# A change to a kernel

A Trainium2 kernel in Tile for eight cores. Each change is traced through the code before it is run; then its result is given, and at the end why.

## The inputs

From the reference program:

~~~python
kernel_name = 'mk_vit_tower_cls_d1_tok_img768_r4_ffe6b0'
~~~

The reference program's inputs, by name, type and shape, before any split over the cores:

~~~text
x: bfloat16 [8, 3, 128, 128]
cls_tok: bfloat16 [1, 1, 192]
L0_tok_W: bfloat16 [768, 192]
L0_tok_b: bfloat16 [192]
L0_tok_positions: bfloat16 [1, 192, 14, 14]
L0_tok_cls_embedding: bfloat16 [1, 1, 192]
L0_attn_Wqr: bfloat16 [192, 192]
L0_attn_Wqi: bfloat16 [192, 192]
L0_attn_Wkr: bfloat16 [192, 192]
L0_attn_Wki: bfloat16 [192, 192]
L0_attn_Wv: bfloat16 [192, 192]
L0_ffn_attn_q: bfloat16 [4, 192, 768]
L0_ffn_attn_k: bfloat16 [4, 192, 768]
L0_ffn_attn_v: bfloat16 [4, 192, 768]
L0_ffn_attn_o: bfloat16 [4, 768, 192]
L0_ffn_ffn_wi: bfloat16 [4, 192, 768]
L0_ffn_ffn_wo: bfloat16 [4, 768, 192]
L0_ffn_ln1: bfloat16 [4, 192]
L0_ffn_ln2: bfloat16 [4, 192]
L0_ffn_ln_f: bfloat16 [192]
L0_ffn_rel_emb: bfloat16 [32, 12]
L0_ffn_gate_w: bfloat16 [2, 192, 8]
L0_ffn_moe_w1: bfloat16 [2, 8, 192, 768]
L0_ffn_moe_w2: bfloat16 [2, 8, 768, 192]
~~~

## The kernel

This version passes the check below.

~~~python
import ml_dtypes
import numpy as np
import concourse.bass as bass
from concourse import mybir
BF = mybir.dt.bfloat16
F32 = mybir.dt.float32
AF = mybir.ActivationFunctionType
OP = mybir.AluOpType
AX = mybir.AxisListType
ET = mybir.EngineType
N = 66
D = 192
H = 12
L = 4
E = 8
FF = 768
NEG_BUCKETS = [0, 1, 2, 3, 4, 5, 6, 7, 8, 8, 8, 8, 9, 9, 9, 9, 10, 10, 10, 10, 10, 10, 10] + [11] * 9 + [12] * 14 + [13] * 18 + [14] * 2
POS_BUCKETS = [0] + [b + 16 for b in NEG_BUCKETS[1:]]
def input_shard_spec():
    return {"x": (("core_a", "core_b", "hbm"), None, None, None)}
def _consts():
    oh = np.zeros((32, 262), np.float32)
    for i in range(131):
        d = i - 65
        b = POS_BUCKETS[d] if d >= 0 else NEG_BUCKETS[-d]
        oh[b, i] = 1.0
        oh[b, 131 + 130 - i] = 1.0
    c = np.zeros((128, 268), np.float32)
    c[:, 0:128] = np.eye(128)
    for j in range(N):
        c[j, 128 + N - 1 - j] = 1.0
    c[0, 194] = 1.0
    c[1, 195] = 1.0
    c[2, 196 : 194 + N] = 1.0
    c[0:N, 260:268] = np.arange(8)
    return c.astype(ml_dtypes.bfloat16), oh.astype(ml_dtypes.bfloat16)
def kernel(tc, ins, outs):
    nc = tc.nc
    out = outs[0]
    cst_np, oh_np = _consts()
    cst_d = nc.inline_tensor(cst_np, name="cst")
    oh_d = nc.inline_tensor(oh_np, name="oh")
    idf_d = nc.inline_tensor(np.eye(96, 128, dtype=np.float32), name="idf")
    scr = nc.dram_tensor("bias_scr", [12, 262], BF)
    with (
        tc.tile_pool(name="w", bufs=1) as wp,
        tc.tile_pool(name="lw", bufs=3) as lwp,
        tc.tile_pool(name="mw", bufs=8) as mwp,
        tc.tile_pool(name="sb", bufs=2) as sp,
        tc.tile_pool(name="ph", bufs=1, space=bass.MemoryType.PSUM) as php,
        tc.tile_pool(name="pa", bufs=7, space=bass.MemoryType.PSUM) as pap,
    ):
        with tc.manual_schedule(engines={ET.PE, ET.Activation, ET.DVE, ET.Pool, ET.SP}):
            mine = _body(tc, nc, ins, scr, cst_d, oh_d, idf_d, wp, lwp, mwp, sp, php, pap)
        every = mwp.tile([33, 8, 2 * D], BF, name="every", tag="w1")
        with tc.collective(replica_groups=[list(range(8))], shared_outs=[every[:]], sems=1) as cc:
            (recv,) = cc.sems
            inc = cc.remote_dma_broadcast_einops(every[:], mine[:], remote_sem=recv, repeat="R p f -> S p R f")
            cc.wait_inc(recv, inc, acquire=[every[:]])
        nc.sync.dma_start(out=out[:, :, :].rearrange("r (p s) f -> p r (s f)", s=2), in_=every[:])
def _body(tc, nc, ins, scr, cst_d, oh_d, idf_d, wp, lwp, mwp, sp, php, pap):
    V, S, G, T = nc.vector, nc.scalar, nc.gpsimd, nc.tensor
    def ps(shape, dt=F32):
        return pap.tile(shape, dt, name="pa", tag="pa")
    def wt(shape, name, dt=BF):
        return wp.tile(shape, dt, name=name)
    def st(shape, name, dt=F32):
        return sp.tile(shape, dt, name=name, tag=name)
    def mm(o, lhsT, rhs, start=False, stop=True):
        T.matmul(o, lhsT, rhs, start=start, stop=stop, skip_group_check=True)
    x2 = lwp.tile([96, 2, FF], BF, name="x2", tag="wv")[:].rearrange("p a b -> p (a b)")
    xin = ins["x"]
    def load_x(r, c, eng):
        eng.dma_start(
            out=x2[r * 48 + c * 16 : r * 48 + (c + 1) * 16, 8 - 8 * r : 1032 - 8 * r].rearrange("p (a w) -> p a w", a=8),
            in_=xin[0, c, :, :].rearrange("(a i) w -> i a w", i=16),
        )
    wtok_t = wt([96, 8 * D + 32], "wtok")
    wtok = wtok_t[:, 0 : 8 * D].rearrange("p (j d) -> p j d", d=D)
    wtv = ins["L0_tok_W"][:, :].rearrange("(p r j) d -> r p (j d)", j=8, r=2)
    cst = wt([128, 268], "cst_sb")
    posf = wt([96, 2, 14, 14], "posf")
    rows = wt([3, D], "rows")
    relb = wt([32, H], "relb")
    oh = wt([32, 262], "oh_sb")
    lnr = wt([9, D], "lnr")
    idf = wt([96, 128], "idf_sb", F32)
    aw = {nm: wt([96, 2, D], "aw" + nm) for nm in ("Wqr", "Wqi", "Wkr", "Wki", "Wv")}
    def load_aw(nm, eng):
        pat = "(c p) d -> p c d" if nm == "Wv" else "(p c) d -> p c d"
        eng.dma_start(out=aw[nm][:], in_=ins["L0_attn_" + nm][:, :].rearrange(pat, p=96))
    nc.sync.dma_start(out=wtok_t[:, 0 : 8 * D], in_=wtv)
    load_x(0, 2, G)
    load_x(1, 2, G)
    for c in range(2):
        load_x(0, c, nc.scalar)
        load_x(1, c, nc.sync)
    nc.sync.dma_start(out=posf[:], in_=ins["L0_tok_positions"][0].rearrange("(c p) a b -> p c a b", p=96))
    nc.scalar.dma_start(out=cst[:], in_=cst_d[:])
    G.dma_start(out=rows[0:1, :], in_=ins["cls_tok"][0, :, :])
    G.dma_start(out=rows[1:2, :], in_=ins["L0_tok_cls_embedding"][0, :, :])
    G.dma_start(out=rows[2:3, :], in_=ins["L0_tok_b"][:].unsqueeze(0))
    load_aw("Wkr", nc.sync)
    load_aw("Wki", nc.sync)
    load_aw("Wqr", nc.sync)
    load_aw("Wqi", nc.sync)
    load_aw("Wv", nc.sync)
    S.preload_act_table_set("natural_log_exp_and_others")
    G.dma_start(out=relb[:], in_=ins["L0_ffn_rel_emb"][:, :])
    G.dma_start(out=oh[:], in_=oh_d[:])
    G.dma_start(out=lnr[0:4, :], in_=ins["L0_ffn_ln1"][:, :])
    G.dma_start(out=lnr[4:8, :], in_=ins["L0_ffn_ln2"][:, :])
    G.dma_start(out=lnr[8:9, :], in_=ins["L0_ffn_ln_f"][:].unsqueeze(0))
    gw = {}
    def late_loads():
        G.dma_start(out=idf[:], in_=idf_d[:])
        for m in range(2):
            gw[2 * m + 1] = wt([96, 2, E], f"gw{m}")
            G.dma_start(out=gw[2 * m + 1][:], in_=ins["L0_ffn_gate_w"][m].rearrange("(c p) e -> p c e", p=96))
    wq, wk, wv, wo, wi, wf = [], [], [], [], [], []
    w1, w2 = {}, {}
    biasR = wt([N, H, N], "biasR")
    biasT = wt([N, H, N], "biasT")
    tb = wt([12, 262], "tb")
    def padded(pool, name, tag, n):
        t = pool.tile([128, n + 32], BF, name=name, tag=tag)
        G.memset(t[:, n : n + 32], 0.0)
        return t
    def load_layer(l):
        for lst, nm, key in ((wq, "wq", "attn_q"), (wk, "wk", "attn_k"), (wv, "wv", "attn_v")):
            t = lwp.tile([96, 2, FF], BF, name=f"{nm}{l}", tag=nm)
            nc.sync.dma_start(out=t[:], in_=ins["L0_ffn_" + key][l].rearrange("(c p) f -> p c f", p=96))
            lst.append(t)
        t = padded(lwp, f"wo{l}", "wo", 6 * D)
        nc.sync.dma_start(out=t[:, 0 : 6 * D].rearrange("p (t d) -> p t d", d=D), in_=ins["L0_ffn_attn_o"][l].rearrange("(t p) d -> p t d", p=128))
        wo.append(t)
        if l == 0:
            nc.sync.dma_start(out=scr[:, :], in_=tb[:])
        t = lwp.tile([96, 2, FF], BF, name=f"wi{l}", tag="wi")
        nc.sync.dma_start(out=t[:], in_=ins["L0_ffn_ffn_wi"][l].rearrange("(c p) f -> p c f", p=96))
        wi.append(t)
        t = padded(lwp, f"wf{l}", "wf", 6 * D)
        nc.sync.dma_start(out=t[:, 0 : 6 * D].rearrange("p (t x) -> p t x", t=3), in_=ins["L0_ffn_ffn_wo"][l].rearrange("(t p s) d -> p t (s d)", p=128, s=2))
        wf.append(t)
        if l == 0:
            scr_t = scr[:, :].tensor
            nc.sync.dma_start(out=biasR[:], in_=bass.AP(scr_t, 0, [[1, N], [262, H], [1, N]]))
            nc.sync.dma_start(out=biasT[:], in_=bass.AP(scr_t, 131, [[1, N], [262, H], [1, N]]))
    def load_moe(l):
        m = l // 2
        w1[l], w2[l] = [], []
        for e in range(0, E, 2):
            a = mwp.tile([96, 2, 2, FF], BF, name=f"w1_{m}_{e}", tag="w1")
            b = padded(mwp, f"w2_{m}_{e}", "w2", 12 * D)
            nc.sync.dma_start(out=a[:], in_=ins["L0_ffn_moe_w1"][m, e : e + 2].rearrange("e (c p) f -> p e c f", p=96))
            nc.sync.dma_start(out=b[:, 0 : 12 * D].rearrange("p (e t x) -> p e t x", e=2, t=3), in_=ins["L0_ffn_moe_w2"][m, e : e + 2].rearrange("e (t p s) d -> p e t (s d)", p=128, s=2))
            w1[l] += [a[:, 0], a[:, 1]]
            w2[l] += [b[:, 0 : 6 * D + 32], b[:, 6 * D : 12 * D + 32]]
    ident = cst[:, 0:128]
    i66 = cst[0:N, 0:N]
    i96 = cst[0:96, 0:96]
    anti = cst[0:N, 128 : 128 + N]
    sel = cst[0:3, 194 : 194 + N]
    ones_t = wt([128, 512], "ones")
    V.memset(ones_t[:], 1.0)
    ones = ones_t[0:96, 0:128]
    def bank():
        return ps([128, 512])
    def warm(n, t=None):
        t = t or bank()
        for _ in range(n):
            T.matmul(t[:], ones_t[:, 0:128], ones_t[:], start=True, stop=True)
    epst = {}
    for e_ in (1e-5, 1e-6, 1e-11, 1e-18):
        t = wt([128, 1], f"eps{len(epst)}", F32)
        V.memset(t[:], e_)
        epst[e_] = t
    kt0 = wt([128, 3, N], "kt0")
    vm = wt([N, 2, 672], "vm")
    V.memset(vm[:], 0.0)
    V.memset(wtok_t[:, 8 * D :], 0.0)
    ob = wt([N, 672], "ob")
    kbd = [wt([128, 6, 2, N], f"kbd{i}") for i in range(2)]
    vbd = [wt([N, 6, 4, 64], f"vbd{i}") for i in range(2)]
    e01 = wt([N, 2, 128], "e01")
    def late_consts():
        G.memset(ob[:], 0.0)
        G.memset(ob[:].rearrange("p (i w) -> p i w", w=112)[:, :, 0:16], 1.0)
        G.memset(e01[:], 0.0)
        G.memset(e01[:, 0, 0:64], 1.0)
        G.memset(e01[:, 1, 64:128], 1.0)
        for i in range(2):
            G.memset(kbd[i][:], 0.0)
            G.memset(vbd[i][:, :, 1:3, :], 0.0)
    posc = wt([96, 2, 14, 8], "posc")
    pcv = posc[:].rearrange("p c a (b g) -> p (c a) b g", g=4)
    pfv = posf[:].rearrange("p c a (b g) -> p (c a) b g", g=7)
    V.tensor_copy(out=pcv[:, :, :, 0:1], in_=pfv[:, :, :, 0:1])
    V.tensor_copy(out=pcv[:, :, :, 1:4], in_=pfv[:, :, :, 1:6:2])
    blk0 = mwp.tile([96, 4, 2, 384], BF, name="blk0", tag="w1")
    def headw(i):
        t = blk0[:, i].rearrange("p c (h w) -> p c h w", w=32)
        return t, t.rearrange("p c (t i) w -> p c i t w", i=4)
    wQ1, wQ1v = headw(0)
    wQ2, wQ2v = headw(1)
    wK1, wK1v = headw(2)
    wVT = blk0[:, 3, :, 0:D]
    def transp(nm):
        tp = ps([96, 2, D], BF)
        for c in range(2):
            for o in range(2):
                dst = tp[:, c, o * 96 : (o + 1) * 96]
                if nm != "Wv":
                    dst = tp[:, c].rearrange("p (h o d) -> p o h d", o=2, d=8)[:, o]
                T.transpose(dst, aw[nm][:, o, c * 96 : (c + 1) * 96], i96)
        return tp, tp[:].rearrange("p c (i t d) -> p c i t d", i=4, d=16)
    hT0_t = php.tile([128, 2, N], F32, name="hT", tag="hT")
    hT0 = hT0_t[0:96]
    warm(8)
    for j in range(8):
        for c in range(2):
            mm(hT0_t[:, c, 2:N], wtok_t[:, j * D + c * 96 : j * D + c * 96 + 128], x2[:, 8 + j : 8 + j + 1009 : 16], start=(j == 0 and c == 0))
    for c in range(2):
        pc = posc[:, c].rearrange("p (b a) g -> p b a g", a=7)
        ho = hT0[:, c, 2:N].rearrange("p (b a g) -> p b a g", a=4, g=8)
        mm(ho[:, :, 0, :], i96, pc[:, :, 0, :])
        mm(ho[:, :, 1:4, :], i96, pc[:, :, 1:6:2, :])
    for c in range(2):
        mm(hT0[:, c, :], rows[:, c * 96 : (c + 1) * 96], sel)
    def chain(ssum, parts, eps, scale, nm, cols=N):
        lg = st([parts, cols], "lg" + nm)
        S.activation(lg[:], ssum, AF.Ln, bias=epst[eps][0:parts, :], scale=scale)
        rs = st([parts, cols], "rs" + nm)
        S.activation(rs[:], lg[:], AF.Exp, scale=-0.5)
        return rs
    def mean_sub(hb, raw, dt, nm):
        ms = ps([128, N])
        for c in range(2):
            mm(ms[:], ones, hb[:, c, :], start=(c == 0))
        hc = st([96, 2, N], "hc" + nm, dt)
        V.scalar_tensor_tensor(hc[:], ms[0:96, :].unsqueeze(1).to_broadcast([96, 2, N]), -1.0 / D, raw[:], op0=OP.mult, op1=OP.add)
        return hc
    def sumsq(sq):
        ss = ps([128, N])
        for c in range(2):
            mm(ss[:], ones, sq[:, c, :], start=(c == 0))
        return ss
    sqp = wt([96, 2, 128], "sqp")
    V.memset(sqp[:], 0.0)
    def sums(sq_, with_col):
        ss = ps([128, N + 1])
        for c in range(2):
            mm(ss[:, 0:N], ones, sq_[:, c, 0:N], start=(c == 0))
        if with_col:
            for c in range(2):
                mm(ss[:, N : N + 1], sq_[:, c, :], ones[:, 0:1])
        return ss
    raw0 = sp.tile([96, 2, N], F32, name="raw0", tag="raw0", bufs=1)
    hb = st([96, 2, N], "hb", BF)
    V.tensor_copy(out=hb[:], in_=hT0)
    S.copy(raw0[:], hT0)
    def put(eng, dst, lo, src, neg=False):
        for c in range(2):
            o_, i_ = dst[:, c, :, :, lo : lo + 16], src[:, c]
            if neg:
                S.mul(o_, i_, -1.0)
            elif eng is S:
                S.copy(o_, i_)
            else:
                eng.tensor_copy(out=o_, in_=i_)
    _, tkr = transp("Wkr")
    put(V, wK1v, 0, tkr)
    _, tki = transp("Wki")
    put(S, wK1v, 16, tki)
    ms = ps([128, N])
    for c in range(2):
        mm(ms[:], ones, hb[:, c, :], start=(c == 0))
    msb = ms[0:96, :].unsqueeze(1).to_broadcast([96, 2, N])
    hcb = st([96, 2, N], "hca", BF)
    V.scalar_tensor_tensor(hcb[:], msb, -1.0 / D, raw0[:], op0=OP.mult, op1=OP.add)
    wb = bank()
    S.activation(sqp[:, :, 0:N], hcb[:], AF.Square)
    _, tqr = transp("Wqr")
    put(V, wQ1v, 0, tqr)
    put(S, wQ2v, 16, tqr, neg=True)
    _, tqi = transp("Wqi")
    warm(2, wb)
    ss = sums(sqp, True)
    put(V, wQ1v, 16, tqi)
    G.tensor_copy(out=wQ2[:, :, :, 0:16], in_=wQ1[:, :, :, 16:32])
    raw0c = sp.tile([96, 2, N], F32, name="raw0c", tag="raw0c", bufs=1)
    V.scalar_tensor_tensor(raw0c[:], msb, -1.0 / D, raw0[:], op0=OP.mult, op1=OP.add)
    rs1 = chain(ss[:], 128, 1e-5, 1.0 / D, "m", N + 1)
    rs, rsc = rs1[:, 0:N], rs1[0:N, N : N + 1]
    def proj(w, t, c):
        return w[:, c].rearrange("p h d -> p (h d)")[:, t * 128 : (t + 1) * 128]
    def project(w):
        p_ = ps([128, 3, N])
        for t in range(3):
            for c in range(2):
                mm(p_[:, t, :], proj(w, t, c), hcb[:, c, :], start=(t == 0 and c == 0))
        return p_
    q12 = wt([128, 6, N], "q12")
    k1p = project(wK1)
    q1p = project(wQ1)
    S.copy(q12[:, 0:3, :], q1p[:])
    V.tensor_tensor(kt0[:], k1p[:], rs.unsqueeze(1).to_broadcast([128, 3, N]), op=OP.mult)
    tb_ps = ps([12, 262])
    T.matmul(tb_ps[:], relb[:], oh[:], start=True, stop=True)
    tp, _ = transp("Wv")
    q2p = project(wQ2)
    S.copy(q12[:, 3:6, :], q2p[:])
    S.copy(tb[:], tb_ps[:])
    V.tensor_copy(out=wVT, in_=tp[:])
    load_layer(0)
    load_layer(1)
    load_moe(1)
    load_layer(2)
    lnw_f = wt([96, 2, 9], "lnw_f", F32)
    pr = [ps([N, 2, 3, N]) for _ in range(4)]
    for g in range(2):
        for o in range(2):
            for t in range(3):
                for i_ in range(2 * g, 2 * g + 2):
                    r = slice(i_ * 32, i_ * 32 + 32)
                    mm(pr[i_][:, o, t, :], q12[r, 3 * o + t, :], kt0[r, t, :], start=(o == 0 and t == 0))
    v0p = ps([N, D])
    for c in range(2):
        mm(v0p[:], hcb[:, c, :], wVT[:, c, :], start=(c == 0))
    zs_ = [st([N, 2, 3, N], "s2") for _ in range(2)]
    s1s = []
    for i_ in range(3):
        s1 = sp.tile([N, 2, 3, N], F32, name="s1", tag="s1", bufs=3)
        S.activation(s1[:], pr[i_][:], AF.Square, scale=rsc)
        s1s.append(s1)
    s3 = sp.tile([N, 2, 3, N], F32, name="s3", tag="s3", bufs=1)
    V.tensor_scalar_mul(s3[:], pr[3][:], rsc)
    s1s.append(s3)
    def zsum(i_, eng):
        eng.tensor_tensor(zs_[i_ // 2][:, i_ % 2], s1s[i_][:, 0], s1s[i_][:, 1], op=OP.add)
    zsum(0, G)
    late_consts()
    late_loads()
    V.tensor_tensor(s3[:], s3[:], s3[:], op=OP.mult)
    zsum(1, V)
    zsum(3, V)
    zsum(2, V)
    zt = [z[:].rearrange("p i t q -> p (i t) q") for z in zs_]
    for c in range(2):
        V.tensor_scalar_mul(
            vm[:, c, :].rearrange("p (i w) -> p i w", w=112)[:, :, 0:16],
            v0p[:, c * 96 : (c + 1) * 96].rearrange("p (i d) -> p i d", d=16),
            rsc,
        )
    lzs, mxl, sds = [], [], []
    for g in range(2):
        lz = sp.tile([N, 6, N], F32, name="lz", tag="s1", bufs=3)
        S.activation(lz[:], zt[g], AF.Ln, bias=epst[1e-18][0:N, :], scale=0.0625)
        ml = st([N, 6], "ml")
        V.tensor_reduce(ml[:], lz[:], axis=AX.X, op=OP.max)
        lzs.append(lz)
        mxl.append(ml)
    for g in range(2):
        S.activation(zt[g], lzs[g][:], AF.Exp, scale=0.5)
        mx = st([N, 6], "mx")
        S.activation(mx[:], mxl[g][:], AF.Exp, scale=0.5)
        sd = st([N, 6, N], "sd", BF)
        V.tensor_tensor(sd[:], zt[g], mx[:].unsqueeze(2).to_broadcast([N, 6, N]), op=OP.subtract)
        sds.append(sd)
    wb = bank()
    warm(14, wb)
    lnp = ps([96, 2, 10], BF)
    for c in range(2):
        T.transpose(lnp[:, c, 0:9], lnr[:, c * 96 : (c + 1) * 96], ident[0:9, 0:9])
    V.tensor_copy(out=lnw_f[:], in_=lnp[:, :, 0:9])
    iota8 = wt([N, 8], "iota8", F32)
    V.tensor_copy(out=iota8[:], in_=cst[0:N, 260:268])
    h1 = wt([96, 2, N], "h1", F32)
    hb = st([96, 2, N], "hb", BF)
    tqs = []
    for g in range(2):
        tq = ps([N, 6, N], BF)
        for j in range(6):
            T.transpose(tq[:, j, :], sds[g][:, j, :], i66)
        tqs.append(tq)
        warm(1, wb)
    pts = []
    for g in range(2):
        pt = st([N, 6, N], "pt", BF)
        S.activation(pt[:], tqs[g][:], AF.Exp)
        pts.append(pt)
    cnb = st([96, 2, N], "hb", BF)
    h1c = sp.tile([96, 2, N], F32, name="h1c", tag="h1c", bufs=1)
    for g in range(2):
        pt = pts[g]
        sm = ps([128, N])
        for j in range(6):
            mm(sm[:], ob[:, j * 96 : j * 96 + 128], pt[:, j, :], start=(j == 0))
        cx = ps([128, N])
        for j in range(6):
            mm(cx[:], vm[:, g, j * 96 : j * 96 + 128], pt[:, j, :], start=(j == 0))
        lg = st([96, N], "lg0")
        S.activation(lg[:], sm[0:96, :], AF.Ln)
        rc = st([96, N], "rc0")
        S.activation(rc[:], lg[:], AF.Exp, scale=-1.0)
        V.tensor_tensor(cnb[:, g, :], cx[0:96, :], rc[:], op=OP.mult)
        V.tensor_tensor(h1c[:, g, :], cnb[:, g, :], raw0c[:, g, :], op=OP.add)
        G.tensor_tensor(h1[:, g, :], cnb[:, g, :], raw0[:, g, :], op=OP.add)
    warm(3, wb)
    hc = mean_sub(cnb, h1c, F32, "b")
    hT_t = php.tile([128, 2, N], F32, name="hT", tag="hT")
    hT = hT_t[0:96]
    hres = wt([96, 2, N], "hres", F32)
    h1T = wt([33, 2, D], "h1T", F32)
    def lnb(col):
        return lnw_f[:, :, col : col + 1].to_broadcast([96, 2, N])
    def bc(rs, n, parts=128):
        return rs[0:parts, :].unsqueeze(1).to_broadcast([parts, n, N])
    def up(w, nx, t, pst, n_, start):
        for c in range(2):
            mm(pst[:, n_, :], w[:, c, t * 128 : (t + 1) * 128], nx[:, c, :], start=(start and c == 0))
    def upf(w, nx, t, pst, n_, start):
        o = (t // 2) * 256 + t % 2
        for c in range(2):
            mm(pst[:, n_, :], w[:, c, o : o + 255 : 2], nx[:, c, :], start=(start and c == 0))
    def down(w, act, t, n_):
        for c in range(2):
            mm(hT_t[:, c, :], w[:, t * D + c * 96 : t * D + c * 96 + 128], act[:, n_, :])
    def downf(w, act, t, n_):
        for c in range(2):
            o = t * D + c * 96
            mm(hT_t[:, c, :], w[:, o : o + 128], act[:, n_, :])
    for l in range(L):
        src = hc[:] if l == 0 else hT
        kb, vb = kbd[l % 2], vbd[l % 2]
        sq = st([96, 2, N], "sq", BF)
        S.activation(sq[:], src, AF.Square)
        hw = st([96, 2, N], "hw", BF)
        V.tensor_tensor(hw[:], src, lnb(l), op=OP.mult)
        qp0, kp0 = ps([128, 3, N]), ps([128, 3, N])
        sb0 = ps([128, 7, N])
        ss = sb0[:, 6, :]
        sps = [sb0[0:N, 0:6, :], ps([N, 6, N])[:]]
        stp = [ps([N, 6, N]) for _ in range(2)]
        qp1 = ps([128, 3, N])
        for g in range(2):
            mm(sps[g], anti, biasR[:, g * 6 : (g + 1) * 6, :], start=True)
        if l == 0:
            warm(2, wb)
        for c in range(2):
            mm(ss, ones, sq[:, c, :])
        for t in range(3):
            up(wq[l], hw, t, qp0, t, t == 0)
        for t in range(3):
            up(wk[l], hw, t, kp0, t, t == 0)
        for t in range(3):
            up(wq[l], hw, 3 + t, qp1, t, t == 0)
        if l == 0:
            rs = chain(ss, 128, 1e-11, (1.0 + 1e-6) / D, "")
            rln = chain(ss[0:96, :], 96, 1e-5, 1.0 / D, "n")
        else:
            rs = chain(ss, 128, 1e-6, 1.0 / D, "")
        nx = st([96, 2, N], "nx", BF)
        G.tensor_tensor(nx[:], hw[:], bc(rs, 2, 96), op=OP.mult)
        if l == 0:
            G.tensor_tensor(hres[:], hc[:], bc(rln, 2, 96), op=OP.mult)
        q = st([128, 6, N], "q", BF)
        V.tensor_tensor(q[:, 0:3, :], qp0[:], bc(rs, 3), op=OP.mult)
        for hh in range(2):
            hs = slice(hh * 64, (hh + 1) * 64)
            V.tensor_tensor(kb[hs, 0:3, hh, :], kp0[hs], rs[hs, :].unsqueeze(1).to_broadcast([64, 3, N]), op=OP.mult)
        V.tensor_tensor(q[:, 3:6, :], qp1[:], bc(rs, 3), op=OP.mult)
        for g in range(2):
            mm(stp[g][:], anti, biasT[:, g * 6 : (g + 1) * 6, :], start=True)
        kp1 = ps([128, 3, N])
        for t in range(3):
            up(wk[l], nx, 3 + t, kp1, t, t == 0)
        for hh in range(2):
            hs = slice(hh * 64, (hh + 1) * 64)
            S.copy(kb[hs, 3:6, hh, :], kp1[hs])
        def scores(g):
            for j in range(3):
                t = 3 * g + j
                mm(sps[g][:, 2 * j : 2 * j + 2, :], q[:, t, :], kb[:, t])
            for j in range(6):
                h = g * 6 + j
                mm(stp[g][:, j, :], kb[:, h // 2, h % 2, :], q[:, h // 2, :])
            ng = st([N, 6], "ng", BF)
            V.tensor_reduce(ng[:], sps[g], axis=AX.X, op=OP.max, negate=True)
            return ng
        def vproj(f, vp, c):
            mm(vp[:], nx[:, c, :], wv[l][:, c, f * 384 : (f + 1) * 384], start=(c == 0))
        def vevac(f, vp, cp):
            cp(vb[:, f * 3 : (f + 1) * 3, 0:4:3, :], vp[:])
        def probs(g, ng):
            for j in range(6):
                mm(stp[g][:, j, :], ng[:, j : j + 1].to_broadcast([N, N]), i66)
            pt = st([N, 6, N], "pt", BF)
            S.activation(pt[:], stp[g][:], AF.Exp)
            return pt
        ngs = [scores(0), scores(1)]
        vp0 = ps([N, 3, 2, 64])
        vproj(0, vp0, 0)
        pts = [probs(0, ngs[0])]
        vproj(0, vp0, 1)
        pts.append(probs(1, ngs[1]))
        vevac(0, vp0, V.tensor_copy)
        vp1 = ps([N, 3, 2, 64])
        vproj(1, vp1, 0)
        vproj(1, vp1, 1)
        vevac(1, vp1, V.tensor_copy)
        if l == 0:
            T.matmul(hT_t[:], idf[:], hres[:], start=True, stop=True, skip_group_check=True)
        lgs = []
        for g in range(2):
            sm = ps([128, 3, N])
            ptv = pts[g][:].rearrange("p (t a) q -> p t a q", a=2)
            for a in range(2):
                mm(sm[:], e01[:, a, :], ptv[:, :, a, :], start=(a == 0))
            lg = sp.tile([128, 3, N], F32, name="lg2", tag="s1", bufs=3)
            S.activation(lg[:], sm[:], AF.Ln)
            lgs.append(lg)
        css, cxs = [], []
        for g in range(2):
            cx = ps([128, 3, N])
            for j in range(6):
                h = g * 6 + j
                a = h % 2
                mm(cx[:, j // 2, :], vb[:, h // 2, 2 * a : 2 * a + 2, :].rearrange("p a d -> p (a d)"), pts[g][:, j, :], start=(j == 0))
            cxs.append(cx)
        for g in range(2):
            rc = sp.tile([128, 3, N], F32, name="rc2", tag="s2")
            S.activation(rc[:], lgs[g][:], AF.Exp, scale=-1.0)
            cs = st([128, 3, N], "cs", BF)
            V.tensor_tensor(cs[:], cxs[g][:], rc[:], op=OP.mult)
            css.append(cs)
        if l == 2:
            hp_ = ps([33, 2, D])
            for s_ in range(2):
                for c in range(2):
                    T.matmul(hp_[:, s_, c * 96 : (c + 1) * 96], h1[:, c, s_ : N : 2], idf[:, 0:96], start=(s_ == 0 and c == 0), stop=True, skip_group_check=True)
            S.copy(h1T[:], hp_[:])
        wb = bank()
        for g in range(2):
            if g == 0 and l != 2:
                warm(2 if l else 3, wb)
            for j in range(3):
                down(wo[l], css[g], g * 3 + j, j)
        moe = l in (1, 3)
        sq = sqp if moe else st([96, 2, N], "sq", BF)
        S.activation(sq[:, :, 0:N], hT, AF.Square)
        ha = st([128, 6, N], "ha", BF)
        hw = st([96, 2, N], "hw", BF)
        V.tensor_tensor(hw[:], hT, lnb(4 + l), op=OP.mult)
        if not moe:
            ss = ps([128, N])
            hps = [ps([128, 3, N]) for _ in range(2)]
            warm(1, wb)
            for c in range(2):
                mm(ss[:], ones, sq[:, c, :], start=(c == 0))
            for t in range(3):
                upf(wi[l], hw, t, hps[0], t, t == 0)
            rs = chain(ss[:], 128, 1e-6, 1.0 / D, "")
            for t in range(3):
                upf(wi[l], hw, 3 + t, hps[1], t, t == 0)
            for g in range(2):
                V.scalar_tensor_tensor(ha[:, 3 * g : 3 * g + 3, :], hps[g][:, 0:3, :], 0.0, bc(rs, 3), op0=OP.max, op1=OP.mult)
            warm(2, wb)
            for t in range(6):
                downf(wf[l], ha, t, t)
            if l == 0:
                load_layer(3)
                load_moe(3)
            continue
        warm(2, wb)
        ss = sums(sqp, True)
        hps = [ps([128, 3, N]) for _ in range(2)]
        gp = ps([N, E])
        for c in range(2):
            mm(gp[:], hw[:, c, :], gw[l][:, c, :], start=(c == 0))
        for g in range(2):
            for t in range(3):
                upf(wi[l], hw, 3 * g + t, hps[g], t, t == 0)
        rs1 = chain(ss[:], 128, 1e-6, 1.0 / D, "m", N + 1)
        rs, rsc = rs1[:, 0:N], rs1[0:N, N : N + 1]
        nx = st([96, 2, N], "nx", BF)
        t8 = st([N, 8], "t8")
        V.max(t8[:], gp[:])
        dl = st([N, 1], "dl")
        V.tensor_tensor(dl[:], t8[:, 1:2], t8[:, 0:1], op=OP.subtract)
        ix = st([N, 8], "ix", mybir.dt.uint32)
        V.max_index(ix[:], t8[:], gp[:])
        V.tensor_tensor(nx[:], hw[:], bc(rs, 2, 96), op=OP.mult)
        ex = st([N, 1], "ex")
        S.activation(ex[:], dl[:], AF.Exp, scale=rsc)
        S.preload_act_table_set("gelu_and_others")
        ixf = st([N, 2], "ixf")
        G.tensor_copy(out=ixf[:], in_=ix[:, 0:2])
        m0 = st([N, E], "m0")
        G.tensor_scalar(m0[:], iota8[:], ixf[:, 0:1], None, op0=OP.is_equal)
        m1 = st([N, E], "m1")
        G.tensor_scalar(m1[:], iota8[:], ixf[:, 1:2], None, op0=OP.is_equal)
        cwb = sp.tile([128, E, N], BF, name="cwb", tag="cwb", bufs=1)
        cw = st([N, E], "cw", BF)
        ges = {}
        def gelu(e, src):
            ge = sp.tile([128, 6, N], BF, name="ge", tag="ge", bufs=5)
            S.activation(ge[:], src[:], AF.Gelu)
            ges[e] = ge
        def w1mm(e, raw=None):
            hp = ps([128, 6, N])
            for t in range(6):
                upf(w1[l][e], nx if raw is None else raw, t, hp, t, t == 0)
            if raw is None:
                gelu(e, hp)
            return hp
        def w2e(e):
            gg = sp.tile([128, 6, N], BF, name="gg", tag="gg", bufs=3)
            V.tensor_tensor(gg[:], ges[e][:], cwb[:, e, :].unsqueeze(1).to_broadcast([128, 6, N]), op=OP.mult)
            for t in range(6):
                downf(w2[l][e], gg, t, t)
        def relu_scaled(g):
            V.scalar_tensor_tensor(ha[:, 3 * g : 3 * g + 3, :], hps[g][:], 0.0, bc(rs, 3), op0=OP.max, op1=OP.mult)
        def cwmm(f):
            cp = ps([128, 4, N])
            for e in range(4):
                mm(cp[:, e, :], cw[:, f * 4 + e : f * 4 + e + 1].to_broadcast([N, 128]), i66, start=(e == 0))
            return cp
        hp0 = w1mm(0, hw)
        w1mm(1)
        relu_scaled(0)
        den = st([N, 1], "den")
        V.tensor_scalar_add(den[:], ex[:], 1.0)
        relu_scaled(1)
        rcp = st([N, 1], "rcp")
        V.reciprocal(rcp[:], den[:])
        cwu = st([N, E], "cwu")
        V.scalar_tensor_tensor(cwu[:], m1[:], ex[:], m0[:], op0=OP.mult, op1=OP.add)
        V.tensor_scalar_mul(cw[:], cwu[:], rcp[:])
        zs = sp.tile([128, 6, N], F32, name="zs", tag="s1", bufs=3)
        V.tensor_tensor(zs[:], hp0[:], bc(rs, 6), op=OP.mult)
        w1mm(2)
        gelu(0, zs)
        for t in range(6):
            downf(wf[l], ha, t, t)
        V.tensor_copy(out=cwb[:, 0:4, :], in_=cwmm(0)[:])
        w1mm(3)
        cp1 = cwmm(1)
        w1mm(4)
        nxt = 5
        for i_, e in enumerate((1, 2, 0, 3, 4, 5, 6, 7)):
            w2e(e)
            if i_ == 1:
                V.tensor_copy(out=cwb[:, 4:8, :], in_=cp1[:])
            if i_ >= 1 and nxt < E:
                w1mm(nxt)
                nxt += 1
                if nxt == E:
                    S.preload_act_table_set("natural_log_exp_and_others")
    sq = st([96, 2, N], "sq", BF)
    S.activation(sq[:], hT, AF.Square)
    fo = sp.tile([96, 2, N], BF, name="fo", tag="fb")
    V.tensor_tensor(fo[:], hT, lnb(8), op=OP.mult)
    ss = ps([33, 2])
    for s_ in range(2):
        for c in range(2):
            mm(ss[:, s_ : s_ + 1], sq[:, c, s_ : N : 2], ones[:, 0:1], start=(s_ == 0 and c == 0))
    ot = ps([33, 2, D], BF)
    for s_ in range(2):
        for c in range(2):
            T.transpose(ot[:, s_, c * 96 : (c + 1) * 96], fo[:, c, s_ : N : 2], i96)
    rs = chain(ss[:], 33, 1e-6, 1.0 / D, "f", 2)
    mine = wt([33, 2 * D], "mine")
    for s_ in range(2):
        V.scalar_tensor_tensor(mine[:, s_ * D : (s_ + 1) * D], ot[:, s_, :], rs[:, s_ : s_ + 1], h1T[:, s_, :], op0=OP.mult, op1=OP.add)
    return mine
~~~

## The check

Each version is built for the chip and then run in the instruction-level simulator with its race detector on. The run must end, and the outputs must be finite and agree with the reference within bounds. A version can fail by a data race, a semaphore race, a deadlock, NaN or inf, wrong values, a read of memory that it has not written, or a refusal by the build. The simulator fills memory that was never written with NaN and refuses most reads of bytes that still belong to an earlier tile. Tile gives a tile its slot at its first write; tiles of one tag take their slots in the order in which the code first writes them, while other ready work may be reordered; a deadlock over slots is found when the kernel is built.

## Change 1, to the kernel above

~~~diff
--- before.py
+++ after.py
@@ -117,6 +117,7 @@
         for m in range(2):
             gw[2 * m + 1] = wt([96, 2, E], f"gw{m}")
             G.dma_start(out=gw[2 * m + 1][:], in_=ins["L0_ffn_gate_w"][m].rearrange("(c p) e -> p c e", p=96))
+    late_loads()
     wq, wk, wv, wo, wi, wf = [], [], [], [], [], []
     w1, w2 = {}, {}
     biasR = wt([N, H, N], "biasR")
@@ -180,7 +181,6 @@
     V.memset(vm[:], 0.0)
     V.memset(wtok_t[:, 8 * D :], 0.0)
     ob = wt([N, 672], "ob")
-    kbd = [wt([128, 6, 2, N], f"kbd{i}") for i in range(2)]
     vbd = [wt([N, 6, 4, 64], f"vbd{i}") for i in range(2)]
     e01 = wt([N, 2, 128], "e01")
     def late_consts():
@@ -190,7 +190,6 @@
         G.memset(e01[:, 0, 0:64], 1.0)
         G.memset(e01[:, 1, 64:128], 1.0)
         for i in range(2):
-            G.memset(kbd[i][:], 0.0)
             G.memset(vbd[i][:, :, 1:3, :], 0.0)
     posc = wt([96, 2, 14, 8], "posc")
     pcv = posc[:].rearrange("p c a (b g) -> p (c a) b g", g=4)
@@ -340,7 +339,6 @@
         eng.tensor_tensor(zs_[i_ // 2][:, i_ % 2], s1s[i_][:, 0], s1s[i_][:, 1], op=OP.add)
     zsum(0, G)
     late_consts()
-    late_loads()
     V.tensor_tensor(s3[:], s3[:], s3[:], op=OP.mult)
     zsum(1, V)
     zsum(3, V)
@@ -432,7 +430,7 @@
             mm(hT_t[:, c, :], w[:, o : o + 128], act[:, n_, :])
     for l in range(L):
         src = hc[:] if l == 0 else hT
-        kb, vb = kbd[l % 2], vbd[l % 2]
+        kb, vb = st([128, 6, N], "kb", BF), vbd[l % 2]
         sq = st([96, 2, N], "sq", BF)
         S.activation(sq[:], src, AF.Square)
         hw = st([96, 2, N], "hw", BF)
@@ -466,25 +464,25 @@
             G.tensor_tensor(hres[:], hc[:], bc(rln, 2, 96), op=OP.mult)
         q = st([128, 6, N], "q", BF)
         V.tensor_tensor(q[:, 0:3, :], qp0[:], bc(rs, 3), op=OP.mult)
-        for hh in range(2):
-            hs = slice(hh * 64, (hh + 1) * 64)
-            V.tensor_tensor(kb[hs, 0:3, hh, :], kp0[hs], rs[hs, :].unsqueeze(1).to_broadcast([64, 3, N]), op=OP.mult)
+        V.tensor_tensor(kb[:, 0:3, :], kp0[:], bc(rs, 3), op=OP.mult)
         V.tensor_tensor(q[:, 3:6, :], qp1[:], bc(rs, 3), op=OP.mult)
         for g in range(2):
             mm(stp[g][:], anti, biasT[:, g * 6 : (g + 1) * 6, :], start=True)
         kp1 = ps([128, 3, N])
         for t in range(3):
             up(wk[l], nx, 3 + t, kp1, t, t == 0)
-        for hh in range(2):
-            hs = slice(hh * 64, (hh + 1) * 64)
-            S.copy(kb[hs, 3:6, hh, :], kp1[hs])
+        S.copy(kb[:, 3:6, :], kp1[:])
         def scores(g):
-            for j in range(3):
-                t = 3 * g + j
-                mm(sps[g][:, 2 * j : 2 * j + 2, :], q[:, t, :], kb[:, t])
-            for j in range(6):
-                h = g * 6 + j
-                mm(stp[g][:, j, :], kb[:, h // 2, h % 2, :], q[:, h // 2, :])
+            for o in range(2):
+                for j in range(3):
+                    t = 3 * g + j
+                    for hh in range(2):
+                        hs = slice(hh * 64, (hh + 1) * 64)
+                        if hh == o:
+                            mm(sps[g][:, 2 * j + hh, :], q[hs, t, :], kb[hs, t, :])
+                        else:
+                            mm(stp[g][:, 2 * j + hh, :], kb[hs, t, :], q[hs, t, :])
+                T.matmul(kp0[:, 0, 0:16], ones_t[:, 0:128], ones_t[:, 0:16], start=True, stop=True, skip_group_check=True)
             ng = st([N, 6], "ng", BF)
             V.tensor_reduce(ng[:], sps[g], axis=AX.X, op=OP.max, negate=True)
             return ng
~~~

### Trace

1. The hunks, in order.
- `late_loads()` moves from after `late_consts()` to just after its definition. It touches `idf`, `gw0`, `gw1` and the gpsimd queue.
- The two `kbd` tiles and their memset go.
- `kb` becomes `st([128, 6, N], "kb", BF)`, tag `kb`, 2 slots.
- `kb` is filled by one V product (0:3) and one S copy (3:6), instead of two half-partition writes each.
- `scores` is split into 64-row matmuls over `o`, `j`, `hh`. After each `o` a matmul writes `kp0[:, 0, 0:16]`.

2. Early `late_loads()`. The body reads `idf`, `idf_d`, `gw`, `wt`, `ins` and `G`. `idf = wt([96, 128], "idf_sb", F32)` comes earlier, and `gw = {}` stands just above the def. Both `gw` tiles sit in `wp` with their own names, so no slot is waited for. Destinations are SBUF and dtypes are as before. The first readers are `T.matmul(hT_t[:], idf[:], ...)` at l=0 and `gw[l]` at l=1, both later in the program, with Tile carrying the dependency. Only timing changes.

3. Any other user of `kbd`? The uses were the memset, the per-layer pick, the two evacuations and the score matmuls, and all are removed or replaced. The `late_consts` loop still clears `vbd[i][:, :, 1:3, :]`. Space: two tiles of 6·2·66·2 = 1584 B leave, and two slots of 6·66·2 = 792 B arrive, so the sum shrinks.

4. Is all of `kb` written before it is read? `V.tensor_tensor(kb[:, 0:3, :], kp0[:], bc(rs, 3))` covers t=0..2 on 128 partitions. `bc` gives [128,3,66], and `rs` has 128 rows from `chain(ss, 128, ...)`. `S.copy(kb[:, 3:6, :], kp1[:])` covers t=3..5. The zeros in the old layout separated heads inside a 128-row contraction. The contraction now runs over 64 rows only, so zeros are not needed. No byte stays unwritten.

5. Indices of `scores`, g=0.
- o=0, j=0: hh=0 writes `sps[0][:,0]` from rows 0:64 of t=0; hh=1 writes `stp[0][:,1]` from rows 64:128.
- o=0, j=2: `sps[0][:,4]` and `stp[0][:,5]`, t=2.
- o=1, j=0: hh=0 writes `stp[0][:,0]`; hh=1 writes `sps[0][:,1]`.
- o=1, j=2: `stp[0][:,4]` and `sps[0][:,5]`.

Each bank gets columns 0..5 exactly once. The old code put head h=6g+j' at t=h//2, half h%2. Here t=3g+j and j'=2j+hh, the same mapping. For g=1, j=1, hh=1: t=4, head 9, column 3, as before. The `sps` operand order is q stationary and kb moving, giving [query, key]; `stp` is the reverse. Both match the old lines.

6. Operand rules. `q[hs, t, :]` and `kb[hs, t, :]` both start at partition 0 or 64, K=64, bf16, with output [66,66] fp32 starting at partition 0. The TensorE page of the Trainium skill allows row positions 0/32/64/96 that match the operands' start. The pair agrees in every call, so the tile positions are legal.

7. Accumulation bits. `mm(sps[g], anti, biasR..., start=True)` and the `biasT` twin set the bits on all six columns of their banks for the quadrants of 66 rows. The new matmuls have start False and write the same 66 rows, so they add to the bias. Does the new start=True matmul clear any of this? Its output is in `kp0`, and the PSUM page confines the clear to the output's own bank. Two live tiles never share a bank, so the bias and partial scores keep their bits.

8. Two row tiles in one bank? The PSUM page says that writes from different row tiles into one bank × quadrant can collide, and Tile gives TensorE pairs within one tile only queue order. For o=0, rows 0:64 write only `sps[g]` and rows 64:128 write only `stp[g]`: separate tiles, separate banks. For o=1 the roles swap. The dangerous pair is `sps[0][:,4]` from the low rows (o=0, j=2) against `sps[0][:,1]` from the high rows (o=1, j=0).

Between them stands `T.matmul(kp0[:, 0, 0:16], ones_t[:, 0:128], ...)`, with K=128, so it occupies all row groups. It must follow the low-row stream in the low rows, and the next high-row matmul must follow it in the high rows. MATMULs also start and complete in program order. The pair is thereby separated by an instruction that shares rows with each. The `stp` pair is symmetric.

9. The edges of `scores`. Before scores(0) come `up(wk[l], nx, ...)` with K=96 and the `anti` matmuls with K=66, which share rows with both halves. The closing matmul of o=1 precedes scores(1), and scores(1) uses other score banks. After the last one come `vproj` with K=96 and `probs` with K=66 onto `stp[0]`, whose high-row writes ended before a full-array matmul. No unlike row tiles meet in a bank.

10. The added matmul's own operands. `ones_t` is [128,512], fully memset by V. The output is [128,16] fp32 against moving [128,16]. The bank of `kp0` is read by V for `kb[:, 0:3]`, and the PE write must wait for that read. Tile tracks it on the still-live tile, and scores needs `kb` anyway. Nothing reads `kp0` afterwards, so the value is harmless.

11. Slots of `pa`, 7 of them, now that `kp0` lives until the end of scores(1). First writes run sb0, sps1, qp0, kp0, qp1, stp0, stp1: seven live. At l=0 the old `wb` is last used by `warm(2, wb)` before qp0, so it frees a slot. The eighth, `kp1`, needs one released: qp0 after `V.tensor_tensor(q[:, 0:3, :], ...)` and qp1 after `q[:, 3:6, :]`. Neither V read waits on kp1 or on scores. During scores the live ones are sb0, sps1, stp0, stp1, kp0, kp1: six. `vp0` is first written after both scores and finds the seventh. No cycle, and this is the same at l=1..3, where the earlier layer's banks drain without these tiles.

12. Engine-side overlap. V reduces `sps[0]` while PE fills `sps[1]`, `stp[1]` and the bank of `kp0`, all different. S reads `kp1`, separate again. Reuse of `kb` at l=2 waits for the layer 0 matmuls by its slot release, and `q` works alike.

13. Weighing. Head mapping, bits, slots and load order close. The riskiest new access is the high-row write to `sps[g]` after low-row writes to the same bank, closed by the K=128 matmul into `kp0`. What remains is whether the race detector accepts that ordering. The forecast is a pass.

Verdict before the run: it passes the check (chance of passing: 84 in 100).

### Result

The version failed with a data race.

~~~text
concourse.bass_interp.WorkerRaceCondition: Worker process crashed during simulation: 1 (exit code 1), 2 (exit code 1), 3 (exit code 1), 4 (exit code 1), 5 (exit code 1), 6 (exit code 1), 7 (exit code 1), 8 (exit code 1)
Worker 1 raised bass_rust.PsumBankConflict: PSUM bank conflict (core 0): PE WRITE(pa_550) and the earlier PE WRITE(pa_550) both use PSUM bank 6, partitions 0-31, and nothing orders them: the earlier instruction is PE instruction #400 and engine PE is only synchronized with PE instructions through #360. PSUM collision: two Tensor Engine matmuls from different row tiles (stationary operands at SBUF partitions 64 and 0, tiling mode 64x128) write the same PSUM bank quadrant (partitions 0-65 and 0-65) without ordering. The PE array runs different row tiles of one tiling mode concurrently; on trn2 t [cut]
Prior Instruction I-607 :  PE Matmult out=[dt.float32@pa_550_set+330:[[396, 66], [1, 66]]] in=[dt.bfloat16@q_588_set+25476:[[396, 64], [1, 66]], dt.bfloat16@kb_541_set+25476:[[396, 64], [1, 66]]] start_tensor_calc=False stop_tensor_calc=True tile_size=(64, 128) tile_position=(64, 0) ldweights=False  layer=timed_kernel
Current Instruction I-609 :  PE Matmult out=[dt.float32@pa_550_set:[[396, 66], [1, 66]]] in=[dt.bfloat16@q_588_set:[[396, 64], [1, 66]], dt.bfloat16@kb_541_set:[[396, 64], [1, 66]]] start_tensor_calc=False stop_tensor_calc=True tile_size=(64, 128) tile_position=(0, 0) ldweights=False  layer=timed_kernel
Prior Instruction Traceback:
File "kernel.py", line 54, in kernel
mine = _body(tc, nc, ins, scr, cst_d, oh_d, idf_d, wp, lwp, mwp, sp, php, pap)
File "kernel.py", line 499, in _body
ngs = [scores(0), scores(1)]
File "kernel.py", line 484, in scores
mm(stp[g][:, 2 * j + hh, :], kb[hs, t, :], q[hs, t, :])
~~~

## Trying a fix

The detector names two PE writes to pa_550, PSUM bank 6. The prior, I-607, comes from the `stp` line: offset 330 is 5·66, column 5, and 25476 is 64·396 + 2·66, rows 64 up of t=2 (g=0, o=0, j=2, hh=1). The current, I-609, has offset 0 and row position 0: `stp[0][:, 0, :]` at o=1, j=0, hh=0. By the code the `kp0` matmul stands between them, yet the detector counts PE as synchronized only through #360, before #400. Step 8 took that matmul for an order. Swapping halves after each `o` set this off; `sps[g]` and g=1 do the same. The message is cut after "on trn2 t". This repair gives each bank one row half. Grouping heads by parity does so without an extra bank or filler matmul.

~~~diff
--- before.py
+++ after.py
@@ -443,5 +443,5 @@
         qp1 = ps([128, 3, N])
         for g in range(2):
-            mm(sps[g], anti, biasR[:, g * 6 : (g + 1) * 6, :], start=True)
+            mm(sps[g], anti, biasR[:, g:H:2, :], start=True)
         if l == 0:
             warm(2, wb)
@@ -468,20 +468,18 @@
         V.tensor_tensor(q[:, 3:6, :], qp1[:], bc(rs, 3), op=OP.mult)
         for g in range(2):
-            mm(stp[g][:], anti, biasT[:, g * 6 : (g + 1) * 6, :], start=True)
+            mm(stp[g][:], anti, biasT[:, g:H:2, :], start=True)
         kp1 = ps([128, 3, N])
         for t in range(3):
             up(wk[l], nx, 3 + t, kp1, t, t == 0)
         S.copy(kb[:, 3:6, :], kp1[:])
-        def scores(g):
-            for o in range(2):
-                for j in range(3):
-                    t = 3 * g + j
-                    for hh in range(2):
-                        hs = slice(hh * 64, (hh + 1) * 64)
-                        if hh == o:
-                            mm(sps[g][:, 2 * j + hh, :], q[hs, t, :], kb[hs, t, :])
-                        else:
-                            mm(stp[g][:, 2 * j + hh, :], kb[hs, t, :], q[hs, t, :])
-                T.matmul(kp0[:, 0, 0:16], ones_t[:, 0:128], ones_t[:, 0:16], start=True, stop=True, skip_group_check=True)
+        for o in range(2):
+            for t in range(6):
+                for hh in range(2):
+                    hs = slice(hh * 64, (hh + 1) * 64)
+                    if o == 0:
+                        mm(sps[hh][:, t, :], q[hs, t, :], kb[hs, t, :])
+                    else:
+                        mm(stp[hh][:, t, :], kb[hs, t, :], q[hs, t, :])
+        def negmax(g):
             ng = st([N, 6], "ng", BF)
             V.tensor_reduce(ng[:], sps[g], axis=AX.X, op=OP.max, negate=True)
@@ -497,5 +495,5 @@
             S.activation(pt[:], stp[g][:], AF.Exp)
             return pt
-        ngs = [scores(0), scores(1)]
+        ngs = [negmax(0), negmax(1)]
         vp0 = ps([N, 3, 2, 64])
         vproj(0, vp0, 0)
@@ -513,7 +511,6 @@
         for g in range(2):
             sm = ps([128, 3, N])
-            ptv = pts[g][:].rearrange("p (t a) q -> p t a q", a=2)
             for a in range(2):
-                mm(sm[:], e01[:, a, :], ptv[:, :, a, :], start=(a == 0))
+                mm(sm[:], e01[:, a, :], pts[a][:, 3 * g : 3 * g + 3, :], start=(a == 0))
             lg = sp.tile([128, 3, N], F32, name="lg2", tag="s1", bufs=3)
             S.activation(lg[:], sm[:], AF.Ln)
@@ -525,5 +522,5 @@
                 h = g * 6 + j
                 a = h % 2
-                mm(cx[:, j // 2, :], vb[:, h // 2, 2 * a : 2 * a + 2, :].rearrange("p a d -> p (a d)"), pts[g][:, j, :], start=(j == 0))
+                mm(cx[:, j // 2, :], vb[:, h // 2, 2 * a : 2 * a + 2, :].rearrange("p a d -> p (a d)"), pts[a][:, h // 2, :], start=(j == 0))
             cxs.append(cx)
         for g in range(2):
~~~

Each of the four score banks now takes 64-row matmuls from one half only. Column t of bank `hh` is head 2t+hh in bias, scores, row maximum and probabilities, and the `sm` and `cx` readers follow it. No bank or slot is added, and `kp0` is released early again. The remaining risk is a 64-row write beside a K=66 write in one bank; the message objects to row tiles of one tiling mode only, so that should stand. Chance of passing: 88 in 100.

The patched version passed the check.

The run confirms that with one row half per score bank the check passes without the `kp0` matmul; it was not run on a chip. This cures the fault: no score bank takes 64-row matmuls from both row halves. The K=66 bias matmuls still write the same banks, and the check does not object to them. One row half per bank is not the only possible repair: a real wait between the two halves would order them too. The 64-row contraction, the dense `kb` and the early `late_loads()` stay. It gives up the separation by group: `sm` and `cx` of g=0 now also need `pts[1]`. Before the layer loop, `pr[i_]` already keeps one row tile per bank.

## Why change 1 failed

The deciding rule is on the PSUM page of the Trainium skill: different row tiles may not access one PSUM bank at the same time, and software has to keep them apart. Tile gives two TensorE accesses to one bank of one tile queue order only, and the detector did not count the full-array matmul as more.

The original kernel used all 128 rows, with zeros in `kbd`, so no two row tiles met in these banks.

Unordered, such writes raise error 1004 on trn2 or give wrong sums. Whether the K=128 matmul would in fact keep them apart on a chip is unclear: it was not run.

The trace in hindsight. Step 8 saw the danger, then closed it with "The pair is thereby separated by an instruction that shares rows with each". That was an inference about array occupancy, with no rule behind it. It also used "MATMULs also start and complete in program order", but the PSUM page makes an exception for different row tiles in one bank and leaves the ordering to software. The printed loop shows neither a wait between o=0 and o=1 nor a separate bank for each row half, so the exception could be applied before the run.

Step 9 ends with "No unlike row tiles meet in a bank", which is false: by step 5 both row halves write every `sps[g]` and `stp[g]` bank. Its remark that scores(1) uses other score banks than scores(0) is true. Step 13 rated the pair as closed and left only the detector in doubt, although that doubt was the deciding question. The head mapping in step 5 and the separate bank of `kp0` in step 7 hold up, and the patched version builds on the first: it regroups the same heads by parity.

To carry over. When a change splits a contraction into row tiles, list for each PSUM bank and 32-partition quadrant the start partitions of the operands of the matmuls that write it. If they differ within one tiling mode, look for a real wait or drain between those writes, or give each row tile its own bank. Do not count queue order, or a full-array matmul placed between them, as that synchronization.
